# A change to a kernel

A Trainium2 kernel in raw Bass. Each change is traced through the code before it is run; then its result is given, and at the end why.

## The inputs

The reference program's inputs, by name, type and shape:

~~~text
L0_attn_x: float32 [16, 512, 256]
L0_attn_Wq: float32 [256, 256]
L0_attn_bq: float32 [256]
L0_attn_Wk: float32 [256, 256]
L0_attn_bk: float32 [256]
L0_attn_Wv: float32 [256, 256]
L0_attn_bv: float32 [256]
L0_attn_Wf: float32 [256, 256]
L0_attn_bf: float32 [256]
L0_ffn_router_w: float32 [256, 16]
L0_ffn_wg_r: float32 [16, 256, 64]
L0_ffn_wu_r: float32 [16, 256, 64]
L0_ffn_wd_r: float32 [16, 64, 256]
L0_ffn_wg_s: float32 [2, 256, 128]
L0_ffn_wu_s: float32 [2, 256, 128]
L0_ffn_wd_s: float32 [2, 128, 256]
~~~

## The kernel

This version passes the check below. Parts that the changes do not touch are left out, as marked.

~~~python
from contextlib import ExitStack
import concourse.bass as bass
from concourse import mybir
F32 = mybir.dt.float32
F32R = mybir.dt.float32r
BF16 = mybir.dt.bfloat16
F16 = mybir.dt.float16
I32 = mybir.dt.int32
ALU = mybir.AluOpType
ACT = mybir.ActivationFunctionType
X = mybir.AxisListType.X
P = 128
B, S, D = 16, 512, 256
H, HD = 16, 16
NT = S // P
ND = D // P
E = 16
ME, MS = 64, 128
NSH = 2
GH = 4
NG = H // GH
UNITS = 10
SETS = ((0, 4), (4, 8), (8, 10))
HB = P // HD
PARTS = 3
ROWS_S = 6 * HD + 3
ROWS_P = ROWS_S + 2
QB = (0, 0, 0, 1, 1, 2)
KB = (0, 1, 2, 0, 1, 0)
EPS = 1e-5
BIG = 1e30
VR = 32
VW = HD + 1
GROUPS = (((0, 6), (6, 16)), ((0, 11), (11, 16)))
RT = 256
N_BIAS = 6
N_ONES = 3
def group_of(l, b):
    for g, (b0, b1) in enumerate(GROUPS[l]):
        if b0 <= b < b1:
            return g
def group_size(l, g):
    return GROUPS[l][g][1] - GROUPS[l][g][0]
CAP = max(group_size(l, g) for l in range(2) for g in range(len(GROUPS[l]))) * S + RT
SPARE = E * CAP
ALL_GROUPS = tuple((l, g) for l in range(2) for g in range(len(GROUPS[l])))
LAST = GROUPS[1][-1][0]
def n_tiles(l, g):
    return group_size(l, g) * S * 2 // RT + E - 1
class Book:
    def __init__(self):
        self.events = {}
        self.final = False
class Signal:
    def __init__(self, ctx, nc, book, name, unit=1):
        self.sem = ctx.enter_context(nc.semaphore(name))
        self.name, self.unit, self.book = name, unit, book
        if not book.final:
            book.events[name] = {}
        self.events = book.events[name]
        self.value = 0
    def step(self, *key):
        self.value += self.unit
        if not self.book.final:
            assert key not in self.events, (self.name, key)
            self.events[key] = self.value
        assert self.events[key] == self.value, (self.name, key)
        return self.sem, self.unit
    def at(self, *key):
        return self.sem, self.events[key] if self.book.final else 1
NAMES = ("PE", "ACT", "DVE", "POOL", "SP")
NORMS = ("moments", "centre", "norm", "transpose")
LAYERED = ("logits", "route", "rank", "position", "gate", "up", "split", "down", "put", "gather", "combine")
BANKS = {"row": 3, "score": 2, "out": 1, "fill": 3}
def norm_buffer(kind, l, b):
    return 1 if kind == "att" else b % 2 if l == 0 else 0
def act_buffer(kind, l, b):
    return 0 if kind == "att" else b % 2 if l == 0 else 1
def y_buffer(l, b):
    return 1 + (b - LAST) % 4 if l == 1 and b >= LAST else 0
class Plan:
    def __init__(self):
        self.queues = {n: {} for n in NAMES}
        self.size = {}
        self.order = {n: [] for n in NAMES}
        self.before, self.bank, self.index = {}, {}, {}
        self.known = set()
    def part(self, at, engine, cost, piece, needs=(), takes=(), lag=0.2):
        name, *of = piece
        line = (name, *of[:2]) if name in NORMS else (name, of[0]) if name in LAYERED else name
        self.queues[engine].setdefault(line, []).append(
            (at, len(self.known), (piece, engine), cost, lag, needs, takes))
        self.known.add((piece, engine))
    def homes(self, kind):
        if kind.startswith("bank/"):
            return list(range(8))
        return list(range(self.size.get(kind, 1)))
    def run(self):
# ... lines 99 to 101 left out
                queue.sort(key=lambda part: part[:2])
                for part in queue:
                    for need in part[5]:
                        assert need in self.known, (part[2], need)
            heads[n] = {kind: 0 for kind in self.queues[n]}
        done, free, tenant, turn, in_use = {}, {n: 0.0 for n in NAMES}, {}, {}, {}
        now, events, self.end = 0.0, [], 0.0
        def finished(freed):
            return all(key in done and done[key][0] <= now for key in freed)
        def place(kind, who):
            if kind.startswith("bank/"):
                use = kind[5:]
                mine = in_use.setdefault(use, [])
                mine[:] = [freed for freed in mine if not finished(freed)]
                if len(mine) >= self.limit(use):
                    return None
                best = None
                for i in range(8):
                    old = tenant.get(("bank", i))
                    if old is None or finished(old[1]):
                        when = -1.0 if old is None else max(done[key][0] for key in old[1])
                        if best is None or when < best[0]:
                            best = when, i
                return None if best is None else ("bank", best[1])
            i = turn.get(kind, 0) % self.size.get(kind, 1)
            old = tenant.get((kind, i))
            return (kind, i) if old is None or finished(old[1]) else None
        while True:
            for n in NAMES:
                if free[n] > now:
                    continue
                best = None
                for kind, queue in self.queues[n].items():
                    i = heads[n][kind]
                    if i == len(queue):
                        continue
                    part = queue[i]
                    if best is not None and best[0][:2] < part[:2]:
                        continue
                    if not all(key in done and done[key][1] <= now for key in part[5]):
                        continue
                    got = []
                    for what, who, freed in part[6]:
                        home = place(what, who)
                        if home is None:
                            break
                        got.append((home, what, who, freed))
                    else:
                        best = part, kind, got
                if best is None:
                    continue
                (_, _, key, cost, lag, _, _), kind, got = best
                heads[n][kind] += 1
                self.order[n].append(key[0])
                for home, what, who, freed in got:
                    old = tenant.get(home)
                    tenant[home] = who, freed
                    if home[0] == "bank":
                        self.bank[who] = home[1]
                        in_use[what[5:]].append(freed)
                    else:
                        self.before[who] = None if old is None else old[0]
                        self.index[who] = home[1]
                        turn[what] = turn.get(what, 0) + 1
                free[n] = now + cost
# ... lines 167 to 177 left out
        assert not left, left
    def limit(self, use):
        return BANKS[use]
    def started(self, key, now, cost):
        pass
def set_of(u):
    return next(c for c, (u0, u1) in enumerate(SETS) if u0 <= u < u1)
def schedule():
# ... lines 186 to 188 left out
    def part(at, engine, cost, piece, *needs, **more):
        plan.part(at, engine, cost, piece, needs, **more)
    def bank(use, key, *freed):
        return "bank/" + use, key, freed
    def moments_and_norm(at, kind, l, b, ready):
        moments, centre, norm = ((name, kind, l, b) for name in ("moments", "centre", "norm"))
        buffer = norm_buffer(kind, l, b)
        freed = [(("transpose", kind, l, b, d), "PE") for d in range(ND)]
        if kind == "ffn":
            freed.append((("position", l, b), "POOL landed"))
        part(at, "DVE", 2.15, moments, ready, takes=[("mom_" + kind, ("mom", kind, l, b), [(norm, "ACT")])])
        part(at + 0.01, "POOL", 1.05, moments, (moments, "DVE"))
        part(at + 0.02, "DVE", 0.2, centre, (moments, "POOL"))
        part(at + 0.02, "ACT", 2.07, norm, (centre, "DVE"),
             takes=[(f"xn{buffer}", ("xn", kind, l, b), freed)])
    def transposes(at, kind, l, b, ready):
        used = [(("up", l, b, NSH - 1), "PE")] if kind == "ffn" else \
            [(("qk", b, 1, w), "PE") for w in range(2)] + [(("v", b, 1), "PE")]
        for d in range(ND):
            piece = "transpose", kind, l, b, d
            takes = [bank("fill", ("xt", kind, l, b, d), (piece, "DVE"))]
            if d == 0:
                takes.append((f"act{act_buffer(kind, l, b)}", ("act", kind, l, b), used))
            part(at, "PE", 0.6, piece, ready, takes=takes, lag=0.3)
            part(at, "ACT", 0.6, piece, (piece, "PE"))
            part(at, "DVE", 0.69, piece, (piece, "ACT"))
    def split(kind, l, b):
        return [(("transpose", kind, l, b, d), "DVE") for d in range(ND)]
# ... lines 217 to 230 left out
    def shared(at, l, b):
# ... lines 232 to 244 left out
        for half in range(2):
            down = "down", l, b, half
            part(at[4 + half], "PE", 1.65, down, *[(("split", l, b, j), "POOL") for j in range(NSH)],
                 takes=[bank("fill", ("y", l, b, half), (down, "DVE"))], lag=0.3)
            part(at[4 + half], "DVE", 0.69, down, (down, "PE"))
        part(at[6], "SP", 0.4, ("put", l, b), *[(("down", l, b, half), "DVE") for half in range(2)], lag=3.7)
    def tile(at, l, g, j, pace=1.0):
        x, weights, flip, hidden, made, put = (
            (name, l, g, j) for name in ("tile x", "tile weights", "tile transpose", "tile hidden", "tile out",
                                         "tile put"))
        sent = [(("position", l, b), "POOL") for b in range(*GROUPS[l][g])]
        part(at - 2.5, "SP", 0.8, x, (("fill", l, g), "SP"), *sent,
             takes=[("t_x", ("t_x", l, g, j), [(flip, "PE")])], lag=4.0)
        part(at - 2.5, "SP", 0.9, weights, (("table", l, g), "DVE"), (("expert weights",), "SP"),
             takes=[("t_w", ("t_w", l, g, j), [(made, "PE")])], lag=4.0)
        part(at, "PE", 0.65, flip, (x, "SP"), takes=[
            bank("fill", ("tx", l, g, j), (flip, "ACT")), ("t_xt", ("t_xt", l, g, j), [(hidden, "PE")])], lag=0.3)
        part(at, "ACT", 0.58, flip, (flip, "PE"))
        part(at + 0.6 * pace, "PE", 1.1, hidden, (flip, "ACT"), (weights, "SP"), takes=[
            bank("fill", ("tgu", l, g, j), (hidden, "DVE")), ("t_th", ("t_th", l, g, j), [(hidden, "DVE")]),
            ("t_h", ("t_h", l, g, j), [(made, "PE")])], lag=0.3)
        part(at + 0.6 * pace, "ACT", 0.38, hidden, (hidden, "PE"))
        part(at + 0.6 * pace, "DVE", 0.84, hidden, (hidden, "ACT"))
        part(at + 1.0 * pace, "PE", 1.1, made, (hidden, "DVE"), takes=[
            bank("fill", ("ty", l, g, j), (made, "ACT"))], lag=0.3)
        part(at + 1.0 * pace, "ACT", 0.6, made, (made, "PE"),
             takes=[("t_y", ("t_y", l, g, j), [(put, "SP landed")])])
        part(at + 2.0 * pace, "SP", 0.57, put, (made, "ACT"), lag=3.0)
    def gathering(at, l, b):
        g = group_of(l, b)
        made = [(("tile put", l, g, j), "SP") for j in range(n_tiles(l, g))]
        gather, combine = ("gather", l, b), ("combine", l, b)
        part(at, "DVE", 1.15, gather, (("table", l, g), "DVE"), (("position", l, b), "POOL"), *made)
        tail = y_buffer(l, b) > 0
        needs = [(("score", B - 1, NG - 1, UNITS - 1), "PE")] if tail else []
        part(at, "POOL", 9.8, gather, (gather, "DVE"), *needs, takes=[
            ("y_tail" if tail else "y_tok", ("y_tok", l, b), [(combine, "DVE")])], lag=2.5)
        if l == 0:
            part(at, "SP", 0.45, gather, (("put", 0, b), "SP"),
                 takes=[("x_att", ("x_att", b), [(("put", 1, b), "SP landed")])], lag=3.7)
        else:
            part(at, "SP", 0.45, gather, (("put", 1, b), "SP"),
                 takes=[("x_ffn", ("x_ffn", 1, b), [(("out", b), "SP landed")])], lag=3.7)
        part(at + 0.5, "DVE", 3.5, combine, (gather, "POOL"), (gather, "SP"))
# ... lines 289 to 294 left out
    part(20.4, "SP", 2.0, ("stack rows",), lag=4.0)
    def feed_forward(g, begin, step, tiles_from, pace):
        b0, b1 = GROUPS[0][g]
        scale = min(1.0, step / 8)
# ... lines 299 to 309 left out
    def sort(at, l, g):
        part(at, "DVE", 2.7, ("table", l, g), *[(("position", l, b), "DVE") for b in range(*GROUPS[l][g])])
        n = ALL_GROUPS.index((l, g))
        old = [(("fill", *ALL_GROUPS[n - 1]), "SP")] if n else []
        part(at + 0.1, "SP", 13.0, ("fill", l, g), (("table", l, g), "DVE"), *old, lag=4.0)
# ... lines 315 to 371 left out
        for m, at in ((0, 9.3), (1, 16.3)):
# ... lines 373 to 403 left out
        pace = max(1.0, (start + 16 * B - t) / n_tiles(1, g))
# ... lines 405 to 412 left out
def build(nc, book, plan, a, out):
    ctx = ExitStack()
    with ctx:
        def sb(name, shape, dt=F32):
            return ctx.enter_context(nc.sbuf_tensor(name, shape, dt))
        def signal(name, unit=1):
            return Signal(ctx, nc, book, name, unit)
        before, order, index = plan.before, plan.order, plan.index
        bank = [ctx.enter_context(nc.psum_tensor(f"bank{i}", [P, 512], F32)) for i in range(8)]
        def psum(*key):
            return bank[plan.bank[key]]
        x_store = nc.dram_tensor("x_store", (B, S, D), F32).ap()
        sorted_x = {(l, g): nc.dram_tensor(f"sorted_x{l}{g}", (SPARE + RT, D), F32).ap()
                    for l, g in ALL_GROUPS}
        sorted_y = {(l, g): nc.dram_tensor(f"sorted_y{l}{g}", (n_tiles(l, g) * RT, D), F32).ap()
                    for l, g in ALL_GROUPS}
        expert_w = nc.dram_tensor("expert_w", (E, P, ND * P + D), F32).ap()
        o_store = nc.dram_tensor("o_store", (B, NG, P, S), F32).ap()
# ... lines 431 to 447 left out
        hs_buf = [[sb(f"hs_buf{j}{c}", [P, S], F32R) for c in range(2)] for j in range(NSH)]
        p_buf = [sb(f"p_buf{c}", [P, u1 - u0, S]) for c, (u0, u1) in enumerate(SETS)]
        o_raw = sb("o_raw", [P, S])
        o_pack = sb("o_pack", [P, 2, S])
        den = sb("den", [P, S])
        t_x = [sb(f"t_x{i}", [P, 2, D]) for i in range(3)]
        t_w = [sb(f"t_w{i}", [P, ND * P + D]) for i in range(3)]
        t_xt = [sb(f"t_xt{i}", [P, ND, RT]) for i in range(2)]
        t_th = sb("t_th", [ME, RT])
        t_h = [sb(f"t_h{i}", [ME, RT]) for i in range(2)]
        t_y = [sb(f"t_y{i}", [P, 2, D]) for i in range(3)]
        stats = sb("stats", [P, NT, 6])
        mom = sb("mom", [P, 5, NT])
        mean = {k: sb(f"mean_{k}", [P, NT]) for k in ("att", "ffn")}
        var_eps = {k: sb(f"var_eps_{k}", [P, NT]) for k in ("att", "ffn")}
        rstd = {k: sb(f"rstd_{k}", [P, NT]) for k in ("att", "ffn")}
        offset = {k: sb(f"offset_{k}", [P, NT]) for k in ("att", "ffn")}
        minus_half = sb("minus_half", [P, NT])
        qk_part = [sb(f"qk_part{i}", [P, PARTS, S], BF16) for i in range(2)]
# ... lines 467 to 514 left out
        tx_out, t_tanh, ty_out = (signal(n) for n in ("tx_out", "t_tanh", "ty_out"))
# ... lines 516 to 520 left out
        th_step = signal("th_step")
# ... lines 522 to 537 left out
        def sem(name):
            return ctx.enter_context(nc.semaphore(name))
# ... lines 540 to 551 left out
        def att_dst(c, w, k):
            ap = w_attn[:, c, w, k, :]
            return ap.rearrange("p (m d h) -> p m h d", m=ND, h=HB) if w < 2 else \
                ap.rearrange("p (m h d) -> p m h d", m=ND, h=HB)
        def att_src(w, k):
            return raw_attn[:, w, k, :].rearrange("p (m h d) -> p m h d", m=ND, h=HB)
# ... lines 558 to 560 left out
        def x_of(kind, l, b):
            return x_att[b % 3] if kind == "att" or l == 1 else x_ffn[b % 2]
        def forward(h):
            return h < H // 2
        def keys(h, qt):
            return (0, P * (qt + 1)) if forward(h) else (P * qt, S)
        def tile_of(g, hh, r):
            kt = r if forward(GH * g) else NT - 1 - r
            q0, q1 = (P * kt, S) if forward(GH * g) else (0, P * (kt + 1))
            unit = (hh, GH + hh, 2 * GH + hh // 2, GH + hh)[r]
            col = (0, 0, 256 * (hh % 2), 384)[r]
            return kt, unit, col, q0, q1
        def unit_tiles(g, u):
            return [(hh, r) for hh in range(GH) for r in range(NT) if tile_of(g, hh, r)[1] == u]
        def row_col(g, hh, r):
            return tile_of(g, hh, r)[2] if forward(GH * g) or r % 2 == 0 else 0 if r == 3 else P
        def row_tile(g, hh, r):
            return NT - 1 - r if forward(GH * g) else r
        def p_of(u):
            c = set_of(u)
            return p_buf[c][:, u - SETS[c][0], :]
        block = ctx.enter_context(nc.Block())
        @block.sync
        def _(sp):
# ... lines 585 to 588 left out
            def rows(t, row):
                return t[bass.ds(row, RT), :].rearrange("(i p) d -> p i d", p=P)
            def do(name, *of):
# ... lines 592 to 601 left out
                elif name == "expert weights":
# ... lines 603 to 606 left out
                    for half in range(2):
                        sp.dma_start(expert_w[:, ME * half:ME * half + ME, ND * P:], w["wd_r"]).then_inc(staged, 16)
                elif name == "stack rows":
                    sp.dma_start(q_stack[6 * HD:ROWS_S, :, :], a["q_rows"]).then_inc(aug_in, 16)
                    sp.dma_start(k_stack[6 * HD:ROWS_P, :, :], a["k_rows"]).then_inc(aug_in, 16)
                elif name == "fill":
                    l, g = of
                    sp.wait_ge(*table_step.at(l, g, "fill"))
                    for e in range(E):
                        row = sp.value_load(fill_i[0:1, e:e + 1])
                        sp.dma_start(rows(sorted_x[l, g], row), zeros[:, :].unsqueeze(1).broadcast_to((P, 2, D))
                                     ).then_inc(*filled.step(l, g, e))
                elif name == "tile x":
                    l, g, j = of
                    i = index["t_x", l, g, j]
                    if j == 0:
                        sp.wait_ge(*table_step.at(l, g, "row"))
                        sp.wait_ge(*filled.at(l, g, E - 1))
                        if (l, g) == (0, 0):
                            sp.wait_ge(spare_in, 16 * len(ALL_GROUPS))
                        b0, b1 = GROUPS[l][g]
                        for b in range(max(b0, b1 - 2), b1):
# ... lines 629 to 632 left out
                    sp.dma_start(t_x[i][:, :, :], rows(sorted_x[l, g], row)).then_inc(*tx_in[i].step(*of))
                elif name == "tile weights":
                    l, g, j = of
                    i = index["t_w", l, g, j]
# ... lines 637 to 639 left out
                            sp.wait_ge(staged, 16 * 6)
                    if before["t_w", l, g, j]:
                        sp.wait_ge(*ty_full.at(*before["t_w", l, g, j][1:]))
                    e = sp.value_load(tile_i[l, g][j:j + 1, 0:1])
                    sp.dma_start(t_w[i][:, :], expert_w[bass.ds(e, 1)].rearrange("e p x -> p (e x)")
                                 ).then_inc(*tw_in[i].step(*of))
                elif name == "tile put":
                    l, g, j = of
                    i = index["t_y", l, g, j]
                    sp.wait_ge(*ty_out.at(*of))
                    sp.dma_start(sorted_y[l, g][RT * j:RT * j + RT].rearrange("(i p) d -> p i d", p=P),
                                 t_y[i][:, :, :]).then_inc(*ty_put[i].step(*of))
                elif name == "gather":
                    l, b = of
                    if l == 0:
                        if b >= 3:
                            sp.wait_ge(*x_put[1, b % 3].at(b - 3))
                        sp.wait_ge(*x_put[0, b % 2].at(b))
                        sp.dma_start(x_att[b % 3][:, :, :], kept[b]).then_inc(*x_got[0, b % 3].step(b))
# ... lines 659 to 704 left out
            for i, n in enumerate(("bq", "bk")):
                for m in range(ND):
                    sp.dma_start(bias_qk[:, i, m:m + 1],
                                 a["L0_attn_" + n][P * m:P * m + P].rearrange("(h d) -> d h", h=HB),
                                 allow_slow_non_contiguous=True).then_inc(bias_in, 16)
            sp.dma_start(bias_v[:, :], a["L0_attn_bv"].rearrange("(k d) -> d k", d=P),
                         allow_slow_non_contiguous=True).then_inc(bias_in, 16)
            sp.dma_start(bias_f[:, :], a["L0_attn_bf"].rearrange("(o d) -> o d", o=1)
                         .broadcast_to((P, D))).then_inc(bias_in, 16)
# ... lines 714 to 723 left out
        def _(pe):
            tenant = {}
            def take(key, freed, *freed_key):
                i = plan.bank[key]
                if i in tenant:
                    old, old_key = tenant[i]
                    pe.wait_ge(*old.at(*old_key))
                tenant[i] = freed, freed_key
                return bank[i]
            def product(dst, left, right, first, last):
                pe.matmul(dst, left(0), right(0), start=first, stop=False, skip_group_check=True)
                pe.matmul(dst, left(0), right(1), start=False, stop=False, skip_group_check=True)
                return pe.matmul(dst, left(1), right(0), start=False, stop=last, skip_group_check=True)
            def act_ready(*key):
                pe.wait_ge(*act_hi.at(*key, ND - 1))
                pe.wait_ge(*act_lo.at(*key, ND - 1))
            def token_product(ps, half, src, w):
                for i in range(2):
                    t = 2 * half + i
                    for d in range(ND):
                        ins = product(ps[:, D * i:D * i + D], lambda c: src[:, c, d, P * t:P * t + P],
                                      lambda c: w_attn[:, c, w, d, :], i == 0 and d == 0, d == ND - 1)
                return ins
            def do(piece, name, *of):
# ... lines 748 to 817 left out
                elif name == "tile transpose":
                    l, g, j = of
                    i = index["t_x", l, g, j]
                    pe.wait_ge(*tx_in[i].at(*of))
                    ps = take(("tx", *of), tx_out, *of)
                    for d in range(ND):
                        for t in range(2):
                            ins = pe.transpose(ps[:, RT * d + P * t:RT * d + P * t + P],
                                               t_x[i][:, t, P * d:P * d + P], ident32)
                    ins.then_inc(*tx_full.step(*of))
                elif name == "tile hidden":
                    l, g, j = of
                    pe.wait_ge(*tw_in[index["t_w", l, g, j]].at(*of))
                    pe.wait_ge(*tx_out.at(*of))
                    ps = take(("tgu", *of), th_step, *of, "u")
                    weights, xt = t_w[index["t_w", l, g, j]], t_xt[index["t_xt", l, g, j]]
                    for d in range(ND):
                        ins = pe.matmul(ps[:, 0:RT], weights[:, P * d:P * d + P], xt[:, d, :], start=(d == 0),
                                        stop=(d == ND - 1))
                    ins.then_inc(*tgu_full.step(*of))
                elif name == "tile out":
                    l, g, j = of
                    pe.wait_ge(*th_step.at(*of, "u"))
                    ps = take(("ty", *of), ty_out, *of)
                    weights, hidden = t_w[index["t_w", l, g, j]], t_h[index["t_h", l, g, j]]
                    for t in range(2):
                        ins = pe.matmul(ps[:, D * t:D * t + D], hidden[:, P * t:P * t + P],
                                        weights[0:ME, ND * P:ND * P + D], start=(t == 0), stop=(t == 1),
                                        skip_group_check=True)
                    ins.then_inc(*ty_full.step(*of))
                elif name == "qk":
                    b, m, w = of
                    if b == 0:
                        pe.wait_ge(*w_lo.at("attn", 3 * ND - 1))
                    act_ready("att", 0, b)
                    xt = act_t[act_buffer("att", 0, b)]
                    ps = take(piece, qk_step, *of)
                    for d in range(ND):
                        ins = product(ps[:, :], lambda c: w_attn[:, c, w, d, P * m:P * m + P],
                                      lambda c: xt[:, c, d, :], d == 0, d == ND - 1)
                    ins.then_inc(*qk_full.step(*of))
                elif name == "v":
# ... lines 860 to 862 left out
                    act_ready("att", 0, b)
                    ps = take(piece, v_out, b, half)
                    token_product(ps, half, act_t[act_buffer("att", 0, b)], 2).then_inc(*v_full.step(*of))
                elif name == "bias":
# ... lines 867 to 953 left out
        def _(act):
            def do(name, *of):
# ... lines 956 to 985 left out
                elif name == "split":
                    l, b, j = of
                    act.wait_ge(*h_step.at(*of, "u"))
                    if before["hs", *of]:
                        act.wait_ge(*y_full.at(*before["hs", *of][1:3], 1))
                    act.activation(hs_buf[j][0][:, :], h_buf[:, :], ACT.Copy).then_inc(*h_hi.step(*of))
                elif name == "norm":
                    kind, l, b = of
# ... lines 994 to 1004 left out
                elif name == "tile transpose":
# ... lines 1006 to 1009 left out
                    act.activation(t_xt[index["t_xt", l, g, j]][:, :, :].rearrange("p k t -> p (k t)"),
                                   psum("tx", *of)[:, :], ACT.Copy).then_inc(*tx_out.step(*of))
                elif name == "tile hidden":
                    act.wait_ge(*tgu_full.at(*of))
                    if before["t_th", *of]:
                        act.wait_ge(*th_step.at(*before["t_th", *of][1:], "g"))
                    act.activation(t_th[:, :], psum("tgu", *of)[0:ME, 0:RT], ACT.Tanh, scale=0.5
                                   ).then_inc(*t_tanh.step(*of))
                elif name == "tile out":
                    l, g, j = of
                    i = index["t_y", l, g, j]
                    act.wait_ge(*ty_full.at(*of))
                    if before["t_y", l, g, j]:
                        act.wait_ge(*ty_put[i].at(*before["t_y", l, g, j][1:]))
                    act.activation(t_y[i][:, :, :].rearrange("p t d -> p (t d)"), psum("ty", *of)[:, :],
                                   ACT.Copy).then_inc(*ty_out.step(*of))
                elif name == "qk":
                    b, m, w = of
                    act.wait_ge(*qk_full.at(*of))
                    if before["qk_part", b, m, w]:
                        _, old, old_m, _ = before["qk_part", b, m, w]
                        act.wait_ge(*scattered[w, old_m].at(old, 5))
                    act.activation(qk_part[w][:, 0, :], psum("qk", *of)[:, :], ACT.Identity,
                                   bias=bias_qk[:, w, m:m + 1]).then_inc(*qk_first.step(*of))
                elif name == "qk rest":
                    b, m, w = of
                    act.wait_ge(*qk_step.at(*of))
                    act.activation(qk_part[w][:, 1, :], rest[w][:, :], ACT.Copy).then_inc(*qk_second.step(*of))
                elif name == "v":
                    b, half = of
# ... lines 1040 to 1047 left out
                elif name == "score":
# ... lines 1049 to 1051 left out
                    if u == SETS[c][0] and before["p", b, g, c]:
                        act.wait_ge(*o_full.at(*before["p", b, g, c][1:]))
                    act.activation(p_of(u), psum("score", *of)[:, :], ACT.Exp).then_inc(*exp_done.step(*of))
                elif name == "o put":
                    b, g = of
# ... lines 1057 to 1064 left out
                elif name == "shift out":
# ... lines 1066 to 1073 left out
                    act.activation(shift_t[p % 2][:, :], psum("shift", b, p)[0:2 * GH * NT, 0:P // 2].bitcast(BF16),
                                   ACT.Copy).then_inc(*shift_out.step(b, p))
                    act.wait_ge(*shift_out.at(b, p))
                    act.dma_start(q_stack[ROWS_S:ROWS_P, GH * p:GH * p + GH, :], shift_t[p % 2][:, :]
# ... lines 1078 to 1085 left out
            act.wait_ge(set_done, 4)
            act.activation(w_route[:, :, 0:E], raw_route, ACT.Copy).then_inc(*w_hi.step("route"))
            for i, (what, w) in enumerate((("gate", w_gate), ("up", w_up), ("down", w_down))):
                act.activation(w[:, 0, :, :].rearrange("p k n -> p (k n)"), raw_shared[:, i, :], ACT.Copy
                               ).then_inc(*w_hi.step(what))
            for piece in order["ACT"]:
                do(*piece)
        @block.vector
        def _(dve):
            def moments(kind, l, b):
# ... lines 1096 to 1124 left out
                dve.scalar_tensor_tensor(var_eps[kind][:, :], mom[:, 3, :], 0.25, mom[:, 4, :], ALU.mult,
                                         ALU.add).then_inc(*norm_step.step(*key, "eps"))
            def centre(kind, l, b):
                dve.wait_ge(*rstd_done.at(kind, l, b))
                dve.wait_ge(*norm_step.at(kind, l, b, "mean"))
                dve.scalar_tensor_tensor(offset[kind][:, :], mean[kind][:, :], -1.0, rstd[kind][:, :], ALU.mult,
                                         ALU.mult).then_inc(*norm_step.step(kind, l, b, "offset"))
            def rest_free(*who):
                if before["rest", *who]:
                    dve.wait_ge(*qk_third.at(*before["rest", *who][2:]))
            def wide(i):
                return top[:, i, :].unsqueeze(2).broadcast_to((P, NT, E))
            def choose(l, b):
                def done(name, ins):
                    ins.then_inc(*route_step.step(l, b, name))
                    dve.wait_ge(*route_step.at(l, b, name))
# ... lines 1141 to 1143 left out
                done("sum", dve.tensor_reduce(logit[:, :, :], psum("route", l, b)[:, :]
                     .rearrange("p (t m) -> p t m", m=P)[:, :, 0:2 * E]
                     .rearrange("p t (c e) -> p t e c", e=E), X, ALU.add))
# ... lines 1147 to 1156 left out
                done("one2", dve.tensor_tensor(two, pick, wide(1), ALU.is_equal))
                dve.tensor_tensor(both[:, :, :], one, two, ALU.add).then_inc(*route_step.step(l, b, "both"))
            def shares(l, b):
                def done(name, ins):
                    ins.then_inc(*route_step.step(l, b, name))
                    dve.wait_ge(*route_step.at(l, b, name))
# ... lines 1163 to 1168 left out
                dve.scalar_tensor_tensor(share[:, b], e_top[:, :, :], 0.25,
                                         top[:, 7, :].unsqueeze(1).broadcast_to((P, 2, NT)),
                                         ALU.mult, ALU.mult).then_inc(*route_step.step(l, b, "share"))
            def place(l, b):
                def done(name, ins):
                    ins.then_inc(*place_step.step(l, b, name))
                    dve.wait_ge(*place_step.at(l, b, name))
                g = group_of(l, b)
                n = b - GROUPS[l][g][0]
                old = base[l, g, n % 2][:, :] if n else region
                ps = psum("rank", l, b)
                dve.wait_ge(*rank_full.at(l, b))
                if n:
                    dve.wait_ge(*place_step.at(l, b - 1, "base"))
                done("rank", dve.tensor_tensor(ranked[:, :, :], ps[:, 0:NT * E].rearrange("p (t e) -> p t e", e=E),
                                               old.unsqueeze(1).broadcast_to((P, NT, E)), ALU.add))
                dve.tensor_tensor(base[l, g, (n + 1) % 2][:, :], ps[:, NT * E:NT * E + E], old, ALU.add
                                  ).then_inc(*place_step.step(l, b, "base"))
                for k in range(2):
                    done(("mine", k), dve.tensor_tensor(placed[:, k], chosen[:, k], ranked[:, :, :], ALU.mult))
                with nc.allow_low_precision(reason="a sum of one whole number and zeros"):
                    dve.tensor_reduce(position[:, b], placed[:, :, :, :], X, ALU.add
                                      ).then_inc(*place_step.step(l, b, "position"))
            def table(l, g):
                def done(name, ins):
                    ins.then_inc(*table_step.step(l, g, name))
                    dve.wait_ge(*table_step.at(l, g, name))
# ... lines 1196 to 1201 left out
                done("fill", dve.tensor_copy(fill_i[:, :], now))
# ... lines 1203 to 1217 left out
                def done(name, ins):
                    ins.then_inc(*find_step.step(l, b, name))
                    dve.wait_ge(*find_step.at(l, b, name))
# ... lines 1221 to 1231 left out
                dve.tensor_tensor(at, at, beyond_rows[:, :], ALU.subtract).then_inc(*find_step.step(l, b, "at"))
# ... lines 1233 to 1250 left out
            def do(name, *of):
# ... lines 1252 to 1271 left out
                elif name == "gate":
# ... lines 1273 to 1276 left out
                    dve.scalar_tensor_tensor(h_buf[:, :], th_buf[:, :], 1.0, psum("gate", *of)[:, :], ALU.add,
                                             ALU.mult).then_inc(*h_step.step(*of, "g"))
                elif name == "up":
                    dve.wait_ge(*h_step.at(*of, "g"))
                    dve.wait_ge(*up_full.at(*of))
                    dve.tensor_tensor(h_buf[:, :], psum("up", *of)[:, :], h_buf[:, :], ALU.mult
                                      ).then_inc(*h_step.step(*of, "u"))
                elif name == "down":
# ... lines 1285 to 1287 left out
                    x = x_of("ffn", l, b)[:, at, :]
                    dve.scalar_tensor_tensor(x, psum("y", *of)[:, :].rearrange("p (t d) -> p t d", d=D), 0.25, x,
                                             ALU.mult, ALU.add).then_inc(*x_new.step("ffn", *of))
                elif name == "tile hidden":
                    l, g, j = of
                    i = index["t_h", l, g, j]
                    dve.wait_ge(*t_tanh.at(*of))
                    if before["t_h", *of]:
                        dve.wait_ge(*ty_full.at(*before["t_h", *of][1:]))
                    ps = psum("tgu", *of)
                    dve.scalar_tensor_tensor(t_h[i][:, :], t_th[:, :], 1.0, ps[0:ME, 0:RT], ALU.add, ALU.mult
                                             ).then_inc(*th_step.step(*of, "g"))
                    dve.wait_ge(*th_step.at(*of, "g"))
                    dve.tensor_tensor(t_h[i][:, :], ps[ME:P, 0:RT], t_h[i][:, :], ALU.mult
                                      ).then_inc(*th_step.step(*of, "u"))
                elif name == "combine":
                    l, b = of
                    x = x_of("att" if l == 0 else "ffn", 0, b)
                    y = tail_y[y_buffer(l, b)]
                    dve.wait_ge(*x_got[l, b % (3 - l)].at(b))
                    dve.wait_ge(*gathered[y_buffer(l, b)].at(l, b, 2 * NT - 1))
                    dve.wait_ge(*route_step.at(l, b, "share"))
                    for k in range(2):
                        for t in range(NT):
                            if k:
                                dve.wait_ge(*combined.at(l, b, t))
                            dve.scalar_tensor_tensor(x[:, t, :], y[:, k, t, :], share[:, b, k, t:t + 1], x[:, t, :],
                                                     ALU.mult, ALU.add).then_inc(*combined.step(l, b, NT * k + t))
                elif name == "qk":
                    b, m, w = of
                    dve.wait_ge(*qk_first.at(*of))
                    rest_free("qk", *of)
                    dve.scalar_tensor_tensor(rest[w][:, :], psum("qk", *of)[:, :], bias_qk[:, w, m:m + 1],
                                             qk_part[w][:, 0, :], ALU.add, ALU.subtract
                                             ).then_inc(*qk_step.step(*of))
                elif name == "bias":
                    dve.wait_ge(*bias_full.at())
                    dve.tensor_tensor(bias_f[:, :], psum("bias")[:, 0:D], bias_f[:, :], ALU.add
                                      ).then_inc(*bias_step.step("sum"))
                elif name == "row":
                    maximum(*of)
# ... lines 1329 to 1378 left out
            for i, (what, w) in enumerate((("gate", w_gate), ("up", w_up), ("down", w_down))):
                dve.wait_ge(*w_hi.at(what))
                dve.tensor_tensor(w[:, 1, :, :].rearrange("p k n -> p (k n)"), raw_shared[:, i, :],
                                  w[:, 0, :, :].rearrange("p k n -> p (k n)").bitcast(F32), ALU.subtract
                                  ).then_inc(*w_lo.step(what))
            for piece in order["DVE"]:
                do(*piece)
        @block.gpsimd
        def _(pool):
            def do(name, *of):
# ... lines 1389 to 1403 left out
                elif name == "gather":
# ... lines 1405 to 1407 left out
                    if b == GROUPS[l][g][0]:
                        n = n_tiles(l, g)
                        for j in range(n - 3, n):
                            pool.wait_ge(*ty_put[index["t_y", l, g, j]].at(l, g, j))
                    if before["y_tok", l, b]:
                        pool.wait_ge(*combined.at(*before["y_tok", l, b][1:], 2 * NT - 1))
# ... lines 1414 to 1429 left out
                elif name == "bias":
                    b, = of
                    if b == 0:
                        pool.wait_ge(*bias_step.at("sum"))
                    pool.wait_ge(*normal.at("att", 0, b, NT - 1))
                    x = x_att[b % 3]
# ... lines 1436 to 1469 left out
_INS = ["L0_attn_x", "L0_attn_Wq", "L0_attn_bq", "L0_attn_Wk", "L0_attn_bk", "L0_attn_Wv", "L0_attn_bv",
        "L0_attn_Wf", "L0_attn_bf", "L0_ffn_router_w", "L0_ffn_wg_r", "L0_ffn_wu_r", "L0_ffn_wd_r",
        "L0_ffn_wg_s", "L0_ffn_wu_s", "L0_ffn_wd_s"]
def constants():
# ... lines 1474 to 1476 left out
    rev = np.tile(np.arange(E, 0, -1, dtype=np.float32), NT)
# ... lines 1478 to 1490 left out
    for _ in range(PARTS):
# ... lines 1492 to 1498 left out
def kernel(**inputs):
# ... lines 1500 to 1506 left out
    for final in (False, True):
        book.final = final
        nc = _bacc.Bacc("TRN2", target_bir_lowering=False, num_devices=1)
        aps = {n: nc.dram_tensor(f"in_{n}", v.shape, _mybir.dt.from_np(v.dtype), kind="ExternalInput").ap()
               for n, v in arrays.items()}
        out = nc.dram_tensor("out_0_dram", (B, S, D), F32, kind="ExternalOutput").ap()
# ... lines 1513 to 1516 left out
~~~

## The check

Each version is built for the chip and then run in the instruction-level simulator with its race detector on. The run must end, and the outputs must be finite and agree with the reference within bounds. A version can fail by a data race, a semaphore race, a deadlock, NaN or inf, wrong values, a read of memory that it has not written, or a refusal by the build. The simulator fills memory that was never written with NaN and refuses most reads of bytes that still belong to an earlier tile.

## Change 1, to the kernel above

~~~diff
--- before.py
+++ after.py
@@ -108,16 +108,18 @@
         now, events, self.end = 0.0, [], 0.0
         def finished(freed):
             return all(key in done and done[key][0] <= now for key in freed)
-        def place(kind, who):
+        def place(kind, got):
             if kind.startswith("bank/"):
                 use = kind[5:]
                 mine = in_use.setdefault(use, [])
                 mine[:] = [freed for freed in mine if not finished(freed)]
-                if len(mine) >= self.limit(use):
+                if len(mine) + sum(what == kind for _, what, _, _ in got) >= self.limit(use):
                     return None
                 best = None
                 for i in range(8):
                     old = tenant.get(("bank", i))
+                    if any(home == ("bank", i) for home, _, _, _ in got):
+                        continue
                     if old is None or finished(old[1]):
                         when = -1.0 if old is None else max(done[key][0] for key in old[1])
                         if best is None or when < best[0]:
@@ -142,7 +144,7 @@
                         continue
                     got = []
                     for what, who, freed in part[6]:
-                        home = place(what, who)
+                        home = place(what, got)
                         if home is None:
                             break
                         got.append((home, what, who, freed))
@@ -264,10 +266,10 @@
             bank("fill", ("tgu", l, g, j), (hidden, "DVE")), ("t_th", ("t_th", l, g, j), [(hidden, "DVE")]),
             ("t_h", ("t_h", l, g, j), [(made, "PE")])], lag=0.3)
         part(at + 0.6 * pace, "ACT", 0.38, hidden, (hidden, "PE"))
-        part(at + 0.6 * pace, "DVE", 0.84, hidden, (hidden, "ACT"))
-        part(at + 1.0 * pace, "PE", 1.1, made, (hidden, "DVE"), takes=[
-            bank("fill", ("ty", l, g, j), (made, "ACT"))], lag=0.3)
-        part(at + 1.0 * pace, "ACT", 0.6, made, (made, "PE"),
+        part(at + 0.6 * pace, "DVE", 0.98, hidden, (hidden, "ACT"))
+        part(at + 1.0 * pace, "PE", 0.65, made, (hidden, "DVE"), takes=[
+            bank("fill", ("ty", l, g, j, t), (made, "ACT")) for t in range(2)], lag=0.3)
+        part(at + 1.0 * pace, "ACT", 0.8, made, (made, "PE"),
              takes=[("t_y", ("t_y", l, g, j), [(put, "SP landed")])])
         part(at + 2.0 * pace, "SP", 0.57, put, (made, "ACT"), lag=3.0)
     def gathering(at, l, b):
@@ -454,7 +456,8 @@
         t_w = [sb(f"t_w{i}", [P, ND * P + D]) for i in range(3)]
         t_xt = [sb(f"t_xt{i}", [P, ND, RT]) for i in range(2)]
         t_th = sb("t_th", [ME, RT])
-        t_h = [sb(f"t_h{i}", [ME, RT]) for i in range(2)]
+        t_g = sb("t_g", [ME, RT])
+        t_h = [sb(f"t_h{i}", [P, RT // 2]) for i in range(2)]
         t_y = [sb(f"t_y{i}", [P, 2, D]) for i in range(3)]
         stats = sb("stats", [P, NT, 6])
         mom = sb("mom", [P, 5, NT])
@@ -646,7 +649,7 @@
                 elif name == "tile put":
                     l, g, j = of
                     i = index["t_y", l, g, j]
-                    sp.wait_ge(*ty_out.at(*of))
+                    sp.wait_ge(*ty_out.at(*of, 1))
                     sp.dma_start(sorted_y[l, g][RT * j:RT * j + RT].rearrange("(i p) d -> p i d", p=P),
                                  t_y[i][:, :, :]).then_inc(*ty_put[i].step(*of))
                 elif name == "gather":
@@ -829,7 +832,7 @@
                     l, g, j = of
                     pe.wait_ge(*tw_in[index["t_w", l, g, j]].at(*of))
                     pe.wait_ge(*tx_out.at(*of))
-                    ps = take(("tgu", *of), th_step, *of, "u")
+                    ps = take(("tgu", *of), th_step, *of, "u", 1)
                     weights, xt = t_w[index["t_w", l, g, j]], t_xt[index["t_xt", l, g, j]]
                     for d in range(ND):
                         ins = pe.matmul(ps[:, 0:RT], weights[:, P * d:P * d + P], xt[:, d, :], start=(d == 0),
@@ -837,13 +840,13 @@
                     ins.then_inc(*tgu_full.step(*of))
                 elif name == "tile out":
                     l, g, j = of
-                    pe.wait_ge(*th_step.at(*of, "u"))
-                    ps = take(("ty", *of), ty_out, *of)
+                    pe.wait_ge(*th_step.at(*of, "u", 1))
                     weights, hidden = t_w[index["t_w", l, g, j]], t_h[index["t_h", l, g, j]]
+                    halves = [take(("ty", *of, t), ty_out, *of, t) for t in range(2)]
                     for t in range(2):
-                        ins = pe.matmul(ps[:, D * t:D * t + D], hidden[:, P * t:P * t + P],
-                                        weights[0:ME, ND * P:ND * P + D], start=(t == 0), stop=(t == 1),
-                                        skip_group_check=True)
+                        at = slice(ME * t, ME * t + ME)
+                        ins = pe.matmul(halves[t][:, 0:D], hidden[at, :], weights[at, ND * P:ND * P + D],
+                                        start=True, stop=True)
                     ins.then_inc(*ty_full.step(*of))
                 elif name == "qk":
                     b, m, w = of
@@ -1021,8 +1024,9 @@
                     act.wait_ge(*ty_full.at(*of))
                     if before["t_y", l, g, j]:
                         act.wait_ge(*ty_put[i].at(*before["t_y", l, g, j][1:]))
-                    act.activation(t_y[i][:, :, :].rearrange("p t d -> p (t d)"), psum("ty", *of)[:, :],
-                                   ACT.Copy).then_inc(*ty_out.step(*of))
+                    for t in range(2):
+                        act.activation(t_y[i][:, t, :], psum("ty", *of, t)[:, 0:D], ACT.Copy
+                                       ).then_inc(*ty_out.step(*of, t))
                 elif name == "qk":
                     b, m, w = of
                     act.wait_ge(*qk_full.at(*of))
@@ -1295,11 +1299,15 @@
                     if before["t_h", *of]:
                         dve.wait_ge(*ty_full.at(*before["t_h", *of][1:]))
                     ps = psum("tgu", *of)
-                    dve.scalar_tensor_tensor(t_h[i][:, :], t_th[:, :], 1.0, ps[0:ME, 0:RT], ALU.add, ALU.mult
+                    if before["t_th", *of]:
+                        dve.wait_ge(*th_step.at(*before["t_th", *of][1:], "u", 1))
+                    dve.scalar_tensor_tensor(t_g[:, :], t_th[:, :], 1.0, ps[0:ME, 0:RT], ALU.add, ALU.mult
                                              ).then_inc(*th_step.step(*of, "g"))
                     dve.wait_ge(*th_step.at(*of, "g"))
-                    dve.tensor_tensor(t_h[i][:, :], ps[ME:P, 0:RT], t_h[i][:, :], ALU.mult
-                                      ).then_inc(*th_step.step(*of, "u"))
+                    for t in range(2):
+                        at = slice(P * t, P * t + P)
+                        dve.tensor_tensor(t_h[i][ME * t:ME * t + ME, :], ps[ME:P, at], t_g[:, at], ALU.mult
+                                          ).then_inc(*th_step.step(*of, "u", t))
                 elif name == "combine":
                     l, b = of
                     x = x_of("att" if l == 0 else "ffn", 0, b)
~~~

### Trace

**Step 1: the hunks in order.**
- `place(kind, got)`: bank choice in the plan now counts and excludes banks already picked for the same part.
- The call becomes `place(what, got)`.
- `tile`: costs change, and `made` on PE takes two "fill" banks, `("ty", l, g, j, t)`.
- Tensors: new `t_g` [64, 256]; `t_h` goes from [64, 256] to [128, 128], two copies.
- SP "tile put": waits for `ty_out` at `(*of, 1)`.
- PE "tile hidden": bank release key becomes `th_step (*of, "u", 1)`.
- PE "tile out": two takes, and two K=64 matmuls on partitions 0..63 and 64..127.
- ACT "tile out": two copies with two `ty_out` steps.
- DVE "tile hidden": a wait on the previous tile, `t_g` as the intermediate, and two `u` products.

**Step 2: can the two halves get one bank?** For t=0, `got` is empty and some bank, say 3, is chosen. For t=1, `got` holds `(("bank", 3), "bank/fill", ...)`. The test `home == ("bank", i)` skips bank 3, so another bank is chosen. The limit check is `len(mine) + 1 >= 3`, so the part needs at most one other fill bank in use. Afterwards both entries are recorded in `in_use` and `tenant`. For non-bank kinds the function picks the index from `turn` and `size` only, then checks that the old tenant is `finished`, and the old `who` parameter was not read. The halves are distinct.

**Step 3: can the planner stall with two banks needed?** Fill banks are held by `tx` until flip ACT, by `tgu` until hidden DVE, by `ty` until made ACT, and by others such as `y` until down DVE. Hidden DVE needs hidden ACT, and neither takes a bank. Made ACT takes `t_y`, freed by an SP put of an earlier tile, whose own made ACT is already done. No printed holder needs a fill bank to finish, so occupancy can fall to one or zero. Fill work in `shared` is partly left out and is not guessed at. A delayed `made` can let other fill work pass, but that work is finite: tile hidden itself stops after two tiles, because `t_h` is freed by made PE. No cycle appears.

**Step 4: PE waits at run time.** `halves = [take(("ty", *of, t), ty_out, *of, t) for t in range(2)]` looks up the same keys that the plan stored. Suppose half 0 goes to bank 3 and half 1 to bank 5. Each take waits for that bank's last tenant, then records `(ty_out, (l,g,j,t))`. A later tenant of bank 5 waits for the `t=1` event, which ACT steps after its second copy. A later tenant of bank 3 waits for `t=0`, and only half 0 lives there. Every awaited event finished earlier in the plan, and each engine follows plan order, so the wait graph has no cycle from these takes.

**Step 5: semaphore values.** For tile 0, `th_step` reads g=1, u0=2, u1=3. For tile 1 it reads 4, 5, 6. There are 39+55+59+35 = 188 tiles, so the last is 562, 563, 564. `ty_out` gives 1, 2 for the first tile, a middle tile n gives 2n+1, 2n+2, and the last gives 375, 376. Each semaphore has one incrementing engine. The old keys `(*of, "u")` and `ty_out (*of)` are replaced in every printed wait; the SP weights wait uses `ty_full`, which is unchanged. The left-out ACT lines 1006 to 1009 cannot be checked for an old key, though a `t_xt` reuse is naturally tied to PE hidden.

**Step 6: is `t_g` overwritten while still read?** It is one buffer. Tile 0 has no predecessor. Tile 1 runs `dve.wait_ge(*th_step.at(*before["t_th", *of][1:], "u", 1))`, value 3, which needs both products that read `t_g`. `t_th` is a single tensor and "tile hidden" is one ordered line, so `before["t_th"]` names the preceding tile, on tile 187 as well. Within a tile, `dve.wait_ge(*th_step.at(*of, "g"))` orders the write before the two reads. The Trainium skill's VectorE page says a same-engine read after write needs such a semaphore, and it is present. ACT overwrites `t_th` after the previous `g`, the only reader. This closes.

**Step 7: is `t_h` complete and safely reused?** `u0` writes partitions 0..63 and `u1` writes 64..127, 128 columns each. PE waits for `("u", 1)`, a count that includes both. The DVE wait on `ty_full` of `before["t_h"]` precedes both writes. That semaphore sits on the second matmul, and the Trainium skill's TensorE page says matmuls complete in program order even across row tiles. Both reads are therefore finished.

**Step 8: are the DVE operands legal?** Inputs are `ps[64:128, at]` in PSUM and `t_g[0:64, at]` in SBUF, with output at partition 0 or 64. All are [64, 128] fp32. Only one tensor is in PSUM and one in SBUF, so the two-SBUF-input quadrant hazard does not arise. The `g` instruction likewise has one of each. Start partitions 0 and 64 fall on quadrant boundaries.

**Step 9: who writes the weights at partitions 64..127?** The second matmul reads `weights[64:128, 256:512]`. "expert weights" stages `expert_w[:, ME * half:ME * half + ME, ND * P:]` from `wd_r` for both halves, so rows 64..127 hold a second copy of the down weights. SP loads all 128 rows into `t_w` after `staged` reaches 96; part of the staging is left out, but both down copies are printed. PE waited for `tw_in` in "tile hidden" of the same tile. The slot is held until `ty_full`. No NaN or wrong half is read.

**Step 10: row tiles and PSUM.** Matmul 0 uses rows 0..63 and matmul 1 rows 64..127, with both operands of each starting together. The PSUM page warns against different row tiles writing one bank at once, but step 2 gives them different banks. Each writes 256 fp32 columns, 1 KiB, with `start=True, stop=True`, so one clear cannot affect the other. K=64 fits the 32-row strips. Earlier tenants were evacuated before the takes.

**Step 11: values.** For t=1, column p of `t_h[64:128]` is `ps[64:128, 128+p] * t_g[:, 128+p]`, which is token 128+p. The product lands in `halves[1][p, 0:256]`, then in `t_y[i][p, 1, :]`, and "tile put" stores row 128+p. This matches the old mapping, with the same fp32 sum over 64 hidden units.

**Step 12: output and space.** ACT waits for `ty_full`, which covers both banks, and for the old put. SP waits for the second copy, whose count covers the first. SBUF: `t_g` adds 1024 bytes per partition, and `t_h` falls from 2048 to 1024. Net growth is zero.

**Step 13: forecast.** No fault was followed to the end. The riskiest access is the second matmul's read of weight partitions 64..127, closed by the two-half staging loop; the next is `t_g` reuse, closed by the `("u", 1)` wait. What remains is an unseen key or a dependence of left-out code on the old schedule. The forecast is a pass.

Verdict before the run: it passes the check (chance of passing: 88 in 100).

### Result

The version passed the check. It also gave the right result on a Trainium2 chip.

## Why change 1 passed

A near version deadlocked:

~~~text
DeadlockException: Deadlock detected!
simulate(): machine quiescent with 18 timeline(s) still parked — deadlock:
  Core 0: PE waits for ACT, ACT waits for PE.
  Core 0: PE is stuck at I-5527 (Matmult, kernel.py:846): ty_out (Sem132) is 0 and must be >= 1. ACT I-18248 (Activation, kernel.py:1026) would add 1, but ACT is stuck at it; 375 more instructions would add to it.
  Core 0: ACT is stuck at I-18248 (Activation, kernel.py:1026): ty_full (Sem117) is 0 and must be >= 1. PE I-5528 (Matmult, kernel.py:846) would add 1, but comes 1 instruction after I-5527, where PE is stuck; 187 more instructions would add to it.
[cut]
~~~

From that version to this one:

~~~diff
--- before.py
+++ after.py
@@ -109,14 +109,16 @@
         def finished(freed):
             return all(key in done and done[key][0] <= now for key in freed)
-        def place(kind, who):
+        def place(kind, got):
             if kind.startswith("bank/"):
                 use = kind[5:]
                 mine = in_use.setdefault(use, [])
                 mine[:] = [freed for freed in mine if not finished(freed)]
-                if len(mine) >= self.limit(use):
+                if len(mine) + sum(what == kind for _, what, _, _ in got) >= self.limit(use):
                     return None
                 best = None
                 for i in range(8):
                     old = tenant.get(("bank", i))
+                    if any(home == ("bank", i) for home, _, _, _ in got):
+                        continue
                     if old is None or finished(old[1]):
                         when = -1.0 if old is None else max(done[key][0] for key in old[1])
@@ -143,5 +145,5 @@
                     got = []
                     for what, who, freed in part[6]:
-                        home = place(what, who)
+                        home = place(what, got)
                         if home is None:
                             break
~~~

The change makes one PE part take two "fill" banks, and without the changes to `place` the planner gives both halves the same bank. `tenant` and `in_use` are updated only after every take of the part is placed, so the second `place` call must see the first choice through `got`. `if any(home == ("bank", i) for home, _, _, _ in got): continue` excludes that bank. `sum(what == kind for _, what, _, _ in got)` counts it against the limit of 3.

The near version lacks both. Nothing that its search reads changes between the two calls, so its second search returns the same free bank. At run time `halves = [take(...) for t in range(2)]` records `(ty_out, (*of, 0))` as tenant, and the second take of that bank waits for this same event before either matmul is issued. The message shows this: PE is stuck at I-5527 because `ty_out` is 0 and must be >= 1. ACT I-18248 would raise it but waits for `ty_full`, which comes from I-5528, the instruction after I-5527.

The rule comes from the code: a bank's next user waits for its previous tenant's release, so two takes made before one producer need different banks. Different banks also meet the Trainium skill's rule that different row tiles must not write one PSUM bank at once. The version passed the simulator and separately gave the right result on the chip.

The trace in hindsight. The forecast was right, and step 2 decided it: it followed `got` into the second search and found the halves distinct. Step 4 gave the wait mechanism but did not say what a shared bank would cause; the near run shows that deadlock. Recounted: 39 + 55 + 59 + 35 = 188 tiles, `th_step` ends at 564 and `ty_out` at 376. The message agrees, with 1 + 375 `ty_out` increments and 1 + 187 `ty_full` increments. SBUF per partition: `t_g` adds 1024 bytes and `t_h` falls from 2048 to 1024. Steps 3, 5 and 9 left unseen lines open (`shared`, the ACT "tile transpose" waits, part of the staging). The pass settles these for this build and run.

To carry over. When a planned part starts to take two resources of one kind, check that the second search excludes and counts the first choice before it is committed. Otherwise a take that waits for the previous tenant can wait for a release that its own part must first make possible.
